# A change to a kernel

A Trainium2 kernel in raw Bass. Each change is traced through the code before it is run; then its result is given, and at the end why.

## The inputs

From the reference program:

~~~python
kernel_name = 'mk_flamingo_gated_d2_seqx_r8_f6f84d'
~~~

The reference program's inputs, by name, type and shape:

~~~text
x: float32 [32, 100, 128]
ctx_1024: float32 [32, 1444, 128]
mask_SxS2_bk0: bool [100, 1444]
g_xattn: float32 [2]
g_ffn: float32 [2]
L0_xattn_wq: float32 [128, 128]
L0_xattn_wk: float32 [128, 128]
L0_xattn_wv: float32 [128, 128]
L0_xattn_wo: float32 [128, 128]
L0_xattn_bo: float32 [128]
L0_ffn_ew: float32 [6, 3]
L0_ffn_act_w: float32 [6]
L0_ffn_We: float32 [20, 128, 128]
L0_ffn_be: float32 [20, 128]
L0_ffn_Wq: float32 [6, 128, 128]
L0_ffn_Wk: float32 [6, 128, 128]
L0_ffn_Wv: float32 [6, 128, 128]
L0_ffn_Wo: float32 [6, 128, 128]
L0_ffn_ln_g: float32 [128]
L0_ffn_ln_b: float32 [128]
L1_xattn_Wq: float32 [128, 128]
L1_xattn_Wk: float32 [128, 128]
L1_xattn_Wv: float32 [128, 128]
L1_xattn_Wo: float32 [128, 128]
L1_ffn_ln1_g: float32 [128]
L1_ffn_ln1_b: float32 [128]
L1_ffn_ln2_g: float32 [128]
L1_ffn_ln2_b: float32 [128]
L1_ffn_w_qkv: float32 [128, 384]
L1_ffn_w_o: float32 [128, 128]
L1_ffn_w_gate: float32 [128, 8]
L1_ffn_w1: float32 [8, 128, 512]
L1_ffn_b1: float32 [8, 512]
L1_ffn_w2: float32 [8, 512, 128]
L1_ffn_b2: float32 [8, 128]
~~~

## The kernel

This version passes the check below. Parts that the changes do not touch are left out, as marked.

~~~python
from contextlib import ExitStack
import concourse.bass as bass
from concourse import mybir
F32 = mybir.dt.float32
BF16 = mybir.dt.bfloat16
U8 = mybir.dt.uint8
ALU = mybir.AluOpType
ACT = mybir.ActivationFunctionType
AX_X = mybir.AxisListType.X
B, S, D = 32, 100, 128
SK = 1444
P = 128
# ... lines 13 to 92 left out
            @block.gpsimd
            def _(pool):
                k = 0
                def link(ins):
                    nonlocal k
                    k += 1
                    ins.then_inc(sem["ident"], 1)
                    pool.wait_ge(sem["ident"], k)
                link(pool.memset(sh.ident[:, :], 0.0))
                link(pool.memset(sh.ident_bf[:, :], 0.0))
                link(pool.memset(sh.minus_half[:, :], -0.5))
                link(pool.memset(sh.head16[:, :], 1.0))
                link(pool.memset(sh.head8[:, :], 1.0))
                link(pool.memset(alternate[:, :, :], 0.0))
                for m in (sh.ident, sh.ident_bf):
                    link(pool.affine_select(out=m[:, :], in_=m[:, :], compare_op=ALU.not_equal, fill=1.0, base=0,
                                            pattern=[[-1, P]], channel_multiplier=1))
                link(pool.affine_select(out=alternate[:, :, :], in_=alternate[:, :, :], compare_op=ALU.not_equal,
                                        fill=1.0, base=0, pattern=[[-1, 2], [-2, P // 2]], channel_multiplier=1))
                for m, heads in ((sh.head16, 16), (sh.head8, 8)):
                    size = P // heads
                    link(pool.affine_select(out=m[:, :], in_=m[:, :], compare_op=ALU.is_ge, fill=0.0, base=0,
                                            pattern=[[-size, heads]], channel_multiplier=1))
                    link(pool.affine_select(out=m[:, :], in_=m[:, :], compare_op=ALU.is_ge, fill=0.0, base=size - 1,
                                            pattern=[[size, heads]], channel_multiplier=-1))
            @block.scalar
            def _(act):
                for n, name in enumerate(("g_xattn", "g_ffn")):
                    act.dma_start(g[:, 2 * n:2 * n + 2], A[name].partition_broadcast(P)).then_inc(sem["g"], 16)
                act.wait_ge(sem["g"], 32)
                nc.scalar.activation(sh.tanh_g[:, :], g[:, :], ACT.Tanh).then_inc(sem["g"], 1)
                for i in range(2):
                    act.wait_ge(sem["tp"], i + 1)
                    nc.scalar.copy(sh.cross_w[:, 4 * i:4 * i + 4, :], ps[i][:, :, :]).then_inc(sem["cp"], 1)
            @block.tensor
            def _(pe):
                pe.wait_ge(sem["loaded"], 128)
                pe.wait_ge(sem["ident"], 13)
                for i in range(2):
                    for j in range(4):
                        mm = nc.tensor.transpose(ps[i][:, j, :], raw[:, 4 * i + j, :], sh.ident[:, :])
                    mm.then_inc(sem["tp"], 1)
            @block.vector
            def _(dve):
                dve.wait_ge(sem["x_loaded"], 16)
                dve.wait_ge(sem["cp"], 2)
                dve.wait_ge(sem["g"], 33)
                dve.wait_ge(sem["ident"], 13)
                nc.vector.tensor_reduce(sh.side[:, :], sh.head16[:, :].rearrange("p (a t) -> p t a", t=2), AX_X, ALU.add
                                        ).then_inc(sem["g"], 1)
                nc.vector.tensor_reduce(sh.row_side[:, :], alternate[:, :, :], AX_X, ALU.add).then_inc(sem["g"], 1)
                dve.wait_ge(sem["g"], 35)
    return sh
PRODUCTS = ((0, 0), (0, 1), (1, 0), (0, 2), (2, 0), (1, 1))
PAIR = 2 * XD
PAIRS = XH // 2
SPLIT = len(PRODUCTS) * PAIR
FOLD = SPLIT + 6
def after(eng, sem, value):
    if not isinstance(value, int) or value > 0:
        eng.wait_ge(sem, value)
class Turn:
    def __init__(self, n, third, r):
        self.n, self.third, self.r = n, third, r
    def plus(self, d):
        return Turn(self.n + d, self.third + (self.r + d) // 3, (self.r + d) % 3)
def cross_attention(nc, ctx, sh, A, layer):
    SCALE = float(XD) ** -0.5
    masked = layer == 1
    wqT, wkT, wvT, woT = (sh.cross_w[:, 4 * layer + n, :] for n in range(4))
# ... lines 163 to 169 stand in the diff
    c = ExitStack()
    with c:
        def sb(name, shape, dt=F32):
            return c.enter_context(nc.sbuf_tensor(f"x{layer}_{name}", shape, dt))
        def dram(name, shape):
            return [nc.dram_tensor(f"x{layer}_{name}{r}", shape, BF16).ap() for r in range(3)]
        def sem(name):
            return ctx.enter_context(nc.semaphore(f"x{layer}_{name}"))
        ctx_raw = sb("ctx_raw", [P, CH, D])
        ctxT = sb("ctxT", [D, SK])
        k_parts = sb("k_parts", [D, 3, SK], BF16)
        k_rest = sb("k_rest", [D, SK])
        k_st = [sb(f"k_st{r}", [P, PAIRS, SK], BF16) for r in range(3)]
        v = [sb(f"v{r}", [P, CH, XH, XD + 1]) for r in range(3)]
        xn, xnT = sb("xn", [S, D]), sb("xnT", [D, S])
        q_parts, q_rest = sb("q_parts", [D, 3, S], BF16), sb("q_rest", [D, S])
        q_par = sb("q_par", [D, 3, 2, S], BF16)
        q_st = [sb(f"q_st{r}", [P, PAIRS, 2 * S], BF16) for r in range(3)]
        max_parts = sb("max_parts", [S, XH, len(COLS)])
        neg_max, rest = sb("neg_max", [S, XH]), sb("rest", [S, 2, XH])
        parts = sb("parts", [S, PAIRS, 3, 2], BF16)
        probs = [sb(f"probs{r}", [P, 4 * S]) for r in range(4)]
        oT = sb("oT", [P, 4 * S])
        rden, o_n, o_nT = sb("rden", [S, XH]), sb("o_n", [S, D]), sb("o_nT", [D, S])
        ln = LayerNorm(c, nc, f"x{layer}_ln", S, sh.minus_half, 1)
        bo = None if masked else sb("bo", [S, D])
        if masked:
            mask_raw = sb("mask_raw", [S, SK], U8)
            mask_q = sb("mask_q", [S, SK], BF16)
            mask_k = sb("mask_k", [P, CH, S], BF16)
        k_dram, q_dram = dram("k_dram", [D, 3, SK]), dram("q_dram", [D, 3, 2 * S])
        def bank(name):
            return c.enter_context(nc.psum_tensor(f"x{layer}_{name}", [P, 512], F32))
        max_ps = [bank(f"max_ps{r}") for r in range(2)]
        exp_ps = [bank(f"exp_ps{r}") for r in range(3)]
        o_ps, prep_ps, misc = bank("o_ps"), bank("prep_ps"), bank("misc")
        ctx_in = sem("ctx_in")
        prep_mm = sem("prep_mm")
        prep_out = sem("prep_out")
        rest_out = sem("rest_out")
        mid_out = sem("mid_out")
        low_out = sem("low_out")
        q_out = sem("q_out")
        max_placed = sem("max_placed")
        k_written = [sem(f"k_written{r}") for r in range(3)]
        q_written = [sem(f"q_written{r}") for r in range(3)]
        k_in = [sem(f"k_in{r}") for r in range(3)]
        q_in = [sem(f"q_in{r}") for r in range(3)]
        max_mm = sem("max_mm")
        max_out = sem("max_out")
        exp_mm = sem("exp_mm")
        exp_out = sem("exp_out")
        pv_mm = sem("pv_mm")
        o_out = sem("o_out")
        xn_out = sem("xn_out")
        parts_out = sem("parts_out")
        pe_misc = sem("pe_misc")
        dve_misc = sem("dve_misc")
        chain_sems = [sem(n) for n in ("norm_chain", "query_chain", "max_chain", "out_chain")]
        var_ready = sem("var_ready")
        rstd_ready = sem("rstd_ready")
        once, first_in = sem("once"), sem("first_in")
        ones_in = sem("ones_in")
        ONCE = 14 if masked else 13
        HEAD = 1 if masked else 0
        class Steps:
            def __init__(self, b):
                n = b.n
                known = isinstance(n, int)
                self.k = HEAD + 5 + n * MISC - (0 if known and n == 0 else 3)
                if known and n > B - 2:
                    self.k -= 2 * (n - (B - 2))
                if known and n > B - 1:
                    self.k -= (n - (B - 1))
            def next(self):
                self.k = self.k + 1
                return self.k - 1
        def turns(eng, body):
            body(Turn(0, 0, 0))
            with eng.Fori(0, (B - 5) // 3) as i:
                for t in range(3):
                    body(Turn(i * 3 + 1 + t, i + (1 + t) // 3, (1 + t) % 3))
            for n in range(B - 4, B):
                body(Turn(n, n // 3, n % 3))
        def there(b, n):
            return not isinstance(b.n, int) or b.n + n < B
        max_at = [[k for k in range(MAXES) if k * MAX_SLOTS // MAXES == s] for s in range(SLOTS)]
        with nc.Block() as block:
            @block.sync
            def _(sp):
                if masked:
                    sp.dma_start(mask_raw[:, :], A["mask_SxS2_bk0"]).then_inc(first_in, 16)
                else:
                    sp.dma_start(bo[:, :], A["L0_xattn_bo"].partition_broadcast(S)).then_inc(first_in, 16)
                def load_ctx(n):
                    sp.dma_start(ctx_raw[:, 0:CH - 1, :], A["ctx_1024"][n, 0:BODY, :].rearrange("(p c) d -> p c d", p=P)
                                 ).then_inc(ctx_in, 16)
                    sp.dma_start(ctx_raw[0:LASTK, CH - 1, :], A["ctx_1024"][n, BODY:SK, :]).then_inc(ctx_in, 16)
                def stack(b, source, through, written, dst, landed, part_of):
                    r = b.r
                    sp.dma_start(through[r], source).then_inc(written[r], 16)
                    sp.wait_ge(written[r], (b.third + 1) * 16)
                    for j, pr in enumerate(PRODUCTS):
                        sp.dma_start(dst[r][PAIR * j:PAIR * j + PAIR, :, :],
                                     through[r][:, pr[part_of], :].rearrange("(p r) n -> r p n", r=PAIR)
                                     ).then_inc(landed[r], 16)
                def stack_q(b):
                    sp.wait_ge(q_out, b.n + 1)
                    after(sp, exp_mm, (b.n - 2) * SLOTS)
                    stack(b, q_par[:, :, :, :].rearrange("d a t q -> d a (t q)"), q_dram, q_written, q_st, q_in, 0)
                def stack_k(b):
                    sp.wait_ge(low_out, (b.n + 1) * 3)
                    stack(b, k_parts[:, :, :], k_dram, k_written, k_st, k_in, 1)
                def turn(b):
                    if there(b, 3):
# ... lines 285 to 292 stand in the diff
                    sp.dma_start(k_st[r][SPLIT:FOLD, :, :], k_st[0][SPLIT:FOLD, :, :]).then_inc(ones_in, 16)
                for n in range(2):
                    sp.wait_ge(prep_out, n * PREP + 3)
                    load_ctx(n + 1)
                    stack_q(Turn(n, 0, n))
                    stack_k(Turn(n, 0, n))
                turns(sp, turn)
            @block.gpsimd
            def _(pool):
                def low(b):
                    for j, (c0, n) in enumerate(COLS):
                        pool.wait_ge(mid_out, b.n * 3 + j + 1)
                        nc.gpsimd.tensor_tensor(k_parts[:, 2, c0:c0 + n], k_rest[:, c0:c0 + n], k_parts[:, 1, c0:c0 + n],
                                                ALU.subtract).then_inc(low_out, 1)
                def root(b):
                    pool.wait_ge(var_ready, b.n + 1)
                    ln.inverse_root(nc).then_inc(rstd_ready, 1)
                def turn(b):
                    if there(b, 2):
                        low(b.plus(2))
                        root(b.plus(2))
                for n in range(2):
                    root(Turn(n, 0, n))
                    low(Turn(n, 0, n))
                turns(pool, turn)
            @block.tensor
            def _(pe):
                pe.sem_inc(pv_mm, 4)
                def prep(b, m):
                    j = m % 3
                    c0, n = COLS[j]
                    if m <= 3 or m >= 7:
                        after(pe, prep_out, b.n * PREP + m)
                    if 4 <= m <= 6:
                        pe.wait_ge(rest_out, b.n * 3 + m - 3)
                    if m == 0:
                        pe.wait_ge(ctx_in, (b.n + 1) * 32)
                    if m < 3:
                        for ch in range(4 * j, 4 * j + 4):
                            k = chunk_keys(ch)
                            mm = nc.tensor.transpose(prep_ps[:, (ch % 4) * P:(ch % 4) * P + k], ctx_raw[0:k, ch, :],
                                                     sh.ident[0:k, 0:k])
                    elif m < 6:
                        mm = nc.tensor.matmul(prep_ps[:, 0:n], wkT, ctxT[:, c0:c0 + n], start=True, stop=True)
                    else:
                        for ch in range(4 * j, 4 * j + 4):
                            k = chunk_keys(ch)
                            mm = nc.tensor.matmul(prep_ps[0:k, (ch % 4) * P:(ch % 4) * P + P],
                                                  ctxT[:, ch * P:ch * P + k], wvT, start=True, stop=True)
                    mm.then_inc(prep_mm, 1)
                def xn_transpose(b, step):
                    after(pe, dve_misc, step)
                    pe.wait_ge(xn_out, b.n + 1)
                    nc.tensor.transpose(misc[:, 0:S], xn[:, :], sh.ident[0:S, 0:S]).then_inc(pe_misc, 1)
                def q_product(b, step):
                    pe.wait_ge(dve_misc, step)
                    nc.tensor.matmul(misc[:, 0:S], wqT, xnT[:, :], start=True, stop=True).then_inc(pe_misc, 1)
                def max_piece(b, i):
                    h, j = i // len(COLS), i % len(COLS)
                    c0, n = COLS[j]
                    if i == 0:
                        pe.wait_ge(k_in[b.r], (b.third + 1) * 96)
                        pe.wait_ge(q_in[b.r], (b.third + 1) * 96)
                    after(pe, max_out, b.n * MAXES + i - 1)
                    out = max_ps[i % 2][0:S, 0:n]
                    if masked:
                        nc.tensor.matmul(out, sh.ident_bf[0:S, 0:S], mask_q[:, c0:c0 + n], start=True, stop=False)
                    nc.tensor.matmul(out, q_st[b.r][0:SPLIT, h // 2, (h % 2) * S:(h % 2) * S + S],
                                     k_st[b.r][0:SPLIT, h // 2, c0:c0 + n], start=not masked, stop=True).then_inc(max_mm, 1)
                def turn_parts(b, step):
                    pe.wait_ge(parts_out, b.n + 1)
                    pe.wait_ge(dve_misc, step)
                    pe.wait_ge(prep_out, (b.n + 2) * PREP if there(b, 1) else B * PREP)
                    for pair in range(PAIRS):
                        bank, place = (misc, prep_ps)[pair // 4], pair % 4 * S
                        mm = nc.tensor.matmul(bank[SPLIT:FOLD, place:place + S], parts[:, pair, :, :].rearrange("q a t -> q (a t)"),
                                              sh.ident_bf[0:S, 0:S], start=True, stop=True)
                    mm.then_inc(pe_misc, 1)
                def exp_piece(b, i):
                    ch, k = i // 4, chunk_keys(i // 4)
                    if i == 0:
                        pe.wait_ge(max_placed, (b.n + 1) * 2)
                    after(pe, exp_out, b.n * SLOTS + i - 2)
                    out = exp_ps[i % 3][0:k, 0:4 * S]
                    if masked:
                        nc.tensor.matmul(out.rearrange("k (h q) -> k h q", h=4), sh.ident_bf[:, 0:k],
                                         mask_k[:, ch, :].unsqueeze(1).to_broadcast([P, 4, S]),
                                         start=True, stop=False, skip_group_check=True)
                    for t in range(2):
                        pair = 2 * (i % 4) + t
                        mm = nc.tensor.matmul(out[:, t * 2 * S:(t + 1) * 2 * S], k_st[b.r][0:FOLD, pair, ch * P:ch * P + k],
                                              q_st[b.r][0:FOLD, pair, :], start=not masked and t == 0, stop=True,
                                              skip_group_check=True)
                    mm.then_inc(exp_mm, 1)
                def values(b, i):
                    ch = i // 4
                    pe.wait_ge(exp_out, b.n * SLOTS + i + 1)
                    if i == 0:
                        after(pe, o_out, b.n)
                    for t in range(2):
                        pair = 2 * (i % 4) + t
                        tile, half = pair % 4, pair // 4
                        mm = nc.tensor.matmul(o_ps[32 * tile:32 * tile + 2 * (XD + 1), half * 2 * S:(half + 1) * 2 * S],
                                              v[b.r][:, ch, 2 * pair:2 * pair + 2, :].rearrange("k h d -> k (h d)"),
                                              probs[i % 4][:, t * 2 * S:(t + 1) * 2 * S], start=(ch == 0 and half == 0),
                                              stop=(ch == CH - 1), skip_group_check=True)
                    mm.then_inc(pv_mm, 1)
                def out_transpose(b, step):
                    pe.wait_ge(dve_misc, step)
                    pe.wait_ge(o_out, b.n + 1)
                    for t in range(4):
                        mm = nc.tensor.transpose(misc[0:S, t * P:t * P + P], oT[:, t * S:t * S + S], sh.ident[:, :])
                    mm.then_inc(pe_misc, 1)
                def out_back(step):
                    pe.wait_ge(dve_misc, step)
                    nc.tensor.transpose(misc[:, 0:S], o_n[:, :], sh.ident[0:S, 0:S]).then_inc(pe_misc, 1)
                def out_product(step):
                    pe.wait_ge(dve_misc, step)
                    nc.tensor.matmul(misc[0:S, 0:D], o_nT[:, :], woT, start=True, stop=True).then_inc(pe_misc, 1)
                def turn(b):
                    steps = Steps(b)
                    for s in range(SLOTS):
                        exp_piece(b, s)
                        if s >= 2:
                            values(b, s - 2)
                        if there(b, 1):
                            for k in max_at[s]:
                                max_piece(b.plus(1), k)
                        if not isinstance(b.n, int) or b.n > 0:
                            if s == 3:
                                out_transpose(b.plus(-1), steps.next())
                            if s == 6:
                                out_back(steps.next())
# ... lines 426 to 433 stand in the diff
                                q_product(b.plus(2), steps.next())
                        if there(b, 1) and s == MAX_SLOTS + 3:
                            turn_parts(b.plus(1), steps.next())
                    values(b, SLOTS - 2)
                    values(b, SLOTS - 1)
                if masked:
                    pe.wait_ge(once, ONCE)
                    whole, side = misc[:, :].bitcast(BF16), prep_ps[:, :].bitcast(BF16)
                    for ch in range(CH):
                        k = chunk_keys(ch)
                        dst = whole[0:k, ch * S:ch * S + S] if ch < 10 else side[0:k, (ch - 10) * S:(ch - 10) * S + S]
                        mm = nc.tensor.transpose(dst, mask_q[:, ch * P:ch * P + k], sh.ident_bf[0:S, 0:S])
                    mm.then_inc(pe_misc, 1)
                    pe.wait_ge(dve_misc, 1)
                for n in range(2):
                    b = Turn(n, 0, n)
                    xn_transpose(b, HEAD + 2 * n)
                    q_product(b, HEAD + 2 * n + 1)
                    for m in range(PREP):
                        prep(b, m)
                b = Turn(0, 0, 0)
                for k in range(MAXES):
                    max_piece(b, k)
                turn_parts(b, HEAD + 4)
                pe.wait_ge(once, ONCE)
                pe.wait_ge(ones_in, 32)
                turns(pe, turn)
                steps = Steps(Turn(B, 0, 0))
                out_transpose(Turn(B - 1, 0, 0), steps.next())
                out_back(steps.next())
                out_product(steps.next())
            @block.scalar
            def _(act):
                def prep(b, m):
                    j = m % 3
                    c0, n = COLS[j]
                    act.wait_ge(prep_mm, b.n * PREP + m + 1)
                    if m < 3:
                        ins = nc.scalar.copy(ctxT[:, c0:c0 + n], prep_ps[:, 0:n])
                    elif m < 6:
                        if m == 3 and (not isinstance(b.n, int) or b.n > 0):
                            before = b.plus(-1)
                            act.wait_ge(k_written[before.r], (before.third + 1) * 16)
                        ins = nc.scalar.copy(k_parts[:, 0, c0:c0 + n], prep_ps[:, 0:n])
                    else:
                        if m == 6:
                            after(act, pv_mm, (b.n - 2) * SLOTS + 4 if not isinstance(b.n, int) or b.n > 2 else 0)
                        chunks = 4 if j < 2 else 3
                        ins = nc.scalar.copy(v[b.r][:, 4 * j:4 * j + chunks, :, 0:XD].rearrange("k c h d -> k (c h) d"),
                                             prep_ps[:, 0:chunks * P].rearrange("k (c d) -> k c d", d=XD))
                        if chunks < 4:
                            ins = nc.scalar.copy(v[b.r][0:LASTK, CH - 1, :, 0:XD],
                                                 prep_ps[0:LASTK, chunks * P:4 * P].rearrange("k (h d) -> k h d", d=XD))
                    ins.then_inc(prep_out, 1)
                def middle(b, j):
                    c0, n = COLS[j]
                    act.wait_ge(rest_out, b.n * 3 + j + 1)
                    nc.scalar.copy(k_parts[:, 1, c0:c0 + n], k_rest[:, c0:c0 + n]).then_inc(mid_out, 1)
                def place_max(b, step):
                    act.wait_ge(pe_misc, step + 1)
                    for t in range(2):
                        ins = nc.scalar.mul(q_st[b.r][SPLIT:FOLD, 4:8, t * S:t * S + S],
                                            prep_ps[SPLIT:FOLD, 0:4 * S].rearrange("a (p q) -> a p q", p=4),
                                            sh.row_side[SPLIT:FOLD, t:t + 1])
                    ins.then_inc(max_placed, 1)
                def exponentials(b, i):
                    k = chunk_keys(i // 4)
                    act.wait_ge(pv_mm, b.n * SLOTS + i + 1)
                    act.wait_ge(exp_mm, b.n * SLOTS + i + 1)
                    nc.scalar.activation(probs[i % 4][0:k, :], exp_ps[i % 3][0:k, 0:4 * S], ACT.Exp, scale=SCALE
                                         ).then_inc(exp_out, 1)
                def turn(b):
                    place_step = Steps(b).k + (3 if not isinstance(b.n, int) or b.n > 0 else 0) + (2 if there(b, 2) else 0)
                    for s in range(SLOTS):
                        exponentials(b, s)
# ... lines 509 to 518 stand in the diff
                    for m in range(PREP):
                        prep(b, m)
                        if 4 <= m <= 6:
                            middle(b, m - 4)
                place_max(Turn(0, 0, 0), HEAD + 4)
                turns(act, turn)
            @block.vector
            def _(dve):
                nc.vector.memset(o_ps[:, :], 0.0).then_inc(once, 1)
                nc.vector.memset(misc[:, :], 0.0).then_inc(once, 1)
                for r in range(3):
                    nc.vector.memset(v[r][:, 0:CH - 1, :, XD:XD + 1], 1.0).then_inc(once, 1)
                    nc.vector.memset(v[r][:, CH - 1, :, :], 0.0).then_inc(once, 1)
                if masked:
                    nc.vector.memset(mask_k[:, CH - 1, :], 0.0).then_inc(once, 1)
                    dve.wait_ge(once, 9)
                else:
                    dve.wait_ge(once, 8)
                for r in range(3):
                    nc.vector.memset(v[r][0:LASTK, CH - 1, :, XD:XD + 1], 1.0).then_inc(once, 1)
                nc.vector.memset(k_st[0][SPLIT:FOLD, :, :], 1.0).then_inc(once, 1)
                dve.wait_ge(first_in, 16)
                if masked:
                    nc.vector.tensor_scalar(mask_q[:, 0:BODY].rearrange("q (c p) -> q c p", p=P),
                                            mask_raw[:, 0:BODY].rearrange("q (p c) -> q c p", p=P),
                                            0.0, NEG, ALU.is_equal, ALU.mult)
                    nc.vector.tensor_scalar(mask_q[:, BODY:SK], mask_raw[:, BODY:SK], 0.0, NEG, ALU.is_equal, ALU.mult
                                            ).then_inc(once, 1)
                    dve.wait_ge(pe_misc, 1)
                    nc.vector.tensor_copy(mask_k[:, 0:10, :].rearrange("k c q -> k (c q)"), misc[:, :].bitcast(BF16)[:, 0:10 * S])
                    side = prep_ps[:, :].bitcast(BF16)
                    nc.vector.tensor_copy(mask_k[:, 10, :], side[:, 0:S])
                    nc.vector.tensor_copy(mask_k[0:LASTK, 11, :], side[0:LASTK, S:2 * S]).then_inc(dve_misc, 1)
                else:
                    nc.vector.tensor_scalar(bo[:, :], bo[:, :], tanh_g, None, ALU.mult).then_inc(once, 1)
                dve.wait_ge(once, ONCE)
                chains = {n: Chain(dve, c_sem, per) for n, (c_sem, per) in
                          dict(norm=(chain_sems[0], 4), query=(chain_sems[1], 4), top=(chain_sems[2], 7),
                               out=(chain_sems[3], 3 if masked else 4)).items()}
                def maximum(b, i):
                    h, j = i // len(COLS), i % len(COLS)
                    dve.wait_ge(max_mm, b.n * MAXES + i + 1)
                    nc.vector.tensor_reduce(max_parts[:, h, j:j + 1], max_ps[i % 2][0:S, 0:COLS[j][1]], AX_X, ALU.max
                                            ).then_inc(max_out, 1)
                def split_max(b):
                    chain = chains["top"]
                    chain.begin(b.n)
                    dve.wait_ge(max_out, (b.n + 1) * MAXES)
                    chain.link(nc.vector.tensor_reduce(neg_max[:, :], max_parts[:, :, :], AX_X, ALU.max))
                    chain.link(nc.vector.tensor_scalar(neg_max[:, :], neg_max[:, :], NEG / 2, -1.0, ALU.max, ALU.mult))
                    def by_pairs(ap):
                        return ap.rearrange("q (p t) -> q p t", t=2)
                    chain.link(nc.vector.tensor_copy(parts[:, :, 0, :], by_pairs(neg_max[:, :])))
                    chain.link(nc.vector.tensor_tensor(by_pairs(rest[:, 0, :]), by_pairs(neg_max[:, :]), parts[:, :, 0, :], ALU.subtract))
                    chain.link(nc.vector.tensor_copy(parts[:, :, 1, :], by_pairs(rest[:, 0, :])))
                    chain.link(nc.vector.tensor_tensor(by_pairs(rest[:, 1, :]), by_pairs(rest[:, 0, :]), parts[:, :, 1, :], ALU.subtract))
                    chain.link(nc.vector.tensor_copy(parts[:, :, 2, :], by_pairs(rest[:, 1, :])))
                    nc.vector.sem_inc(parts_out, 1)
                    chain.end()
                def place_max(b, step):
                    dve.wait_ge(pe_misc, step + 1)
                    shape = [FOLD - SPLIT, 4, 2, S]
                    nc.vector.tensor_tensor(q_st[b.r][SPLIT:FOLD, 0:4, :].rearrange("a p (t q) -> a p t q", t=2),
                                            misc[SPLIT:FOLD, 0:4 * S].rearrange("a (p q) -> a p q", p=4).unsqueeze(2).to_broadcast(shape),
                                            sh.row_side[SPLIT:FOLD, :].unsqueeze(1).unsqueeze(3).to_broadcast(shape), ALU.mult
                                            ).then_inc(dve_misc, 1)
                    dve.wait_ge(dve_misc, step + 1)
                    nc.vector.sem_inc(max_placed, 1)
                def norm_begin(b):
                    chains["norm"].begin(b.n)
                    norm_stats(chains["norm"], nc, sh.x[:, bass.ds(b.n, 1), :], ln, LN_EPS, var_ready)
# ... lines 590 to 596 left out
                    dve.wait_ge(pe_misc, step + 1)
                    nc.vector.tensor_copy(xnT[:, :], misc[:, 0:S]).then_inc(dve_misc, 1)
                def split_q(b, step):
                    chain = chains["query"]
                    chain.begin(b.n)
                    dve.wait_ge(pe_misc, step + 1)
                    chain.link(nc.vector.tensor_copy(q_parts[:, 0, :], misc[:, 0:S]))
                    nc.vector.tensor_tensor(q_rest[:, :], misc[:, 0:S], q_parts[:, 0, :], ALU.subtract).then_inc(dve_misc, 1)
                    dve.wait_ge(dve_misc, step + 1)
                    chain.link(nc.vector.tensor_copy(q_parts[:, 1, :], q_rest[:, :]))
                    chain.link(nc.vector.tensor_tensor(q_parts[:, 2, :], q_rest[:, :], q_parts[:, 1, :], ALU.subtract))
                    if not isinstance(b.n, int) or b.n > 0:
                        before = b.plus(-1)
                        dve.wait_ge(q_written[before.r], (before.third + 1) * 16)
                    chain.link(nc.vector.tensor_tensor(q_par[:, :, :, :], q_parts[:, :, :].unsqueeze(2).to_broadcast([D, 3, 2, S]),
                                                       sh.side[:, :].unsqueeze(1).unsqueeze(3).to_broadcast([D, 3, 2, S]), ALU.mult))
                    nc.vector.sem_inc(q_out, 1)
                    chain.end()
                def k_less_high(b, j):
                    c0, n = COLS[j]
                    dve.wait_ge(prep_out, b.n * PREP + 3 + j + 1)
                    after(dve, low_out, b.n * 3)
                    nc.vector.tensor_tensor(k_rest[:, c0:c0 + n], prep_ps[:, 0:n], k_parts[:, 0, c0:c0 + n], ALU.subtract
                                            ).then_inc(rest_out, 1)
                def out_sums(b):
                    dve.wait_ge(pv_mm, (b.n + 1) * SLOTS + 4)
                    nc.vector.tensor_copy(oT[:, :], o_ps[:, 0:4 * S]).then_inc(o_out, 1)
                def out_divide(b, step):
                    chain = chains["out"]
                    chain.begin(b.n)
                    dve.wait_ge(pe_misc, step + 1)
                    m = misc[0:S, :].rearrange("q (a t j d) -> q a t j d", a=2, t=2, j=4)
                    r = rden[:, :].rearrange("q (a j t) -> q a t j", a=2, t=2)
                    o = o_n[:, :].rearrange("q (a j t d) -> q a t j d", a=2, t=2, d=XD)
                    for t in range(2):
                        chain.count(nc.vector.tensor_scalar(r[:, :, t, :], m[:, :, t, :, t * (XD + 1) + XD], 1e-9, None, ALU.max))
                    chain.wait()
                    chain.link(nc.vector.reciprocal(rden[:, :], rden[:, :]))
                    for t in range(2):
                        ins = nc.vector.tensor_tensor(o[:, :, t, :, :], m[:, :, t, :, t * (XD + 1):t * (XD + 1) + XD],
                                                      r[:, :, t, :].unsqueeze(3).to_broadcast([S, 2, 4, XD]), ALU.mult)
                    ins.then_inc(dve_misc, 1)
                def out_copy(step):
                    dve.wait_ge(pe_misc, step + 1)
                    nc.vector.tensor_copy(o_nT[:, :], misc[:, 0:S]).then_inc(dve_misc, 1)
                def out_add(b, step):
                    dve.wait_ge(pe_misc, step + 1)
                    ins = nc.vector.scalar_tensor_tensor(sh.x[:, b.n, :], misc[0:S, 0:D], tanh_g, sh.x[:, b.n, :],
                                                         ALU.mult, ALU.add)
                    if not masked:
                        chains["out"].link(ins)
                        ins = nc.vector.tensor_tensor(sh.x[:, b.n, :], sh.x[:, b.n, :], bo[:, :], ALU.add)
                    ins.then_inc(dve_misc, 1)
                    chains["out"].end()
                def turn(b):
                    steps = Steps(b)
                    first, second, third = steps.k, steps.k + 1, steps.k + 2
                    ended = not isinstance(b.n, int) or b.n > 0
                    if ended:
                        out_sums(b.plus(-1))
                        steps.k = steps.k + 3
                    for s in range(SLOTS):
                        if there(b, 1):
                            for k in max_at[s]:
                                maximum(b.plus(1), k)
                        if ended:
                            if s == 4:
                                out_divide(b.plus(-1), first)
                            if s == 7:
                                out_copy(second)
# ... lines 667 to 677 stand in the diff
                            if s == 23:
                                split_q(b.plus(2), steps.next())
                        if there(b, 1) and s == MAX_SLOTS:
                            split_max(b.plus(1))
                        if there(b, 1) and s == MAX_SLOTS + 3:
                            place_max(b.plus(1), steps.next())
                for n in range(2):
                    b = Turn(n, 0, n)
                    norm_begin(b)
                    norm_end(b)
                    copy_xnT(HEAD + 2 * n)
                    split_q(b, HEAD + 2 * n + 1)
                    for j in range(3):
                        k_less_high(b, j)
                b = Turn(0, 0, 0)
                for k in range(MAXES):
                    maximum(b, k)
                split_max(b)
                place_max(b, HEAD + 4)
                turns(dve, turn)
                last = Turn(B - 1, 0, 0)
                steps = Steps(Turn(B, 0, 0))
                out_sums(last)
                out_divide(last, steps.next())
                out_copy(steps.next())
                out_add(last, steps.next())
GB = 4
GT = GB * S
GROUPS = B // GB
UH = 4
def ffn0_edges():
    nodes, first = [], 0
    for c in range(6):
        n = min(c + 1, 5)
        source = c - n
        nodes.append(((c - 1, source, source + n // 2), (first + n - 1, first, first + n // 2)))
        first += n
    return nodes
class At:
    def __init__(self, n, pair, k):
        self.n, self.pair, self.k = n, pair, k
        self.node, self.slot = k // 2, k % 2
        self.group = pair * 2 + self.slot
    def plus(self, d):
        return At(self.n + d, self.pair + (self.k + d) // 12, (self.k + d) % 12)
def cell_ffn(nc, ctx, sh, A):
    NODES = ffn0_edges()
    NN = len(NODES)
    HEADS, SIZE = 8, D // 8
    SCALE = float(SIZE) ** -0.5
    UNITS = 2 * GB
    TOTAL = GROUPS * NN
    tanh_g = sh.tanh_g[0:S, 2:3]
    FIRST0, NEXT0 = ("tokens", "Wo", "query", "Wq"), ("Wo", "query", "Wq")
    FIRST1, NEXT1 = ("key", "Wk", "last", "value", "Wv"), ("key", "Wk", "value", "Wv")
    def count(a, what, first, later):
        if isinstance(a.n, int) and a.n >= TOTAL:
            return (GROUPS // 2) * (2 * len(first) + 10 * len(later)) + a.n - TOTAL
        names = first if a.k < 2 else later
        ahead = a.k * len(first) if a.k < 2 else 2 * len(first) + (a.k - 2) * len(later)
        return a.pair * (2 * len(first) + 10 * len(later)) + ahead + names.index(what)
    def count0(a, what):
        return count(a, what, FIRST0, NEXT0)
    def count1(a, what):
        return count(a, what, FIRST1, NEXT1)
    def known(a):
        return isinstance(a.n, int)
    def prepares(a):
        return not known(a) or a.n < TOTAL
    def finishes(a):
        return not known(a) or a.n >= 2
    c = ExitStack()
    with c:
        def sb(name, shape, dt=F32):
# ... lines 752 to 1135 left out
    def plus(self, d):
        return Group(self.n + d, self.pair + (self.slot + d) // 2, (self.slot + d) % 2)
# ... lines 1138 to 1186 left out
        before = sb("before", [S, E, E])
# ... lines 1188 to 1696 left out
~~~

## The check

Each version is built for the chip and then run in the instruction-level simulator with its race detector on. The run must end, and the outputs must be finite and agree with the reference within bounds. A version can fail by a data race, a semaphore race, a deadlock, NaN or inf, wrong values, a read of memory that it has not written, or a refusal by the build. The simulator fills memory that was never written with NaN and refuses most reads of bytes that still belong to an earlier tile.

## Change 1, to the kernel above

~~~diff
--- before.py
+++ after.py
@@ -163,7 +163,7 @@
     tanh_g = sh.tanh_g[0:S, layer:layer + 1]
     MAXES = XH * len(COLS)
     SLOTS = 4 * CH
-    MAX_SLOTS = 38 if not masked else 40
+    MAX_SLOTS = 42
     PREP = 9
     MISC = 6
     BODY = (CH - 1) * P
@@ -285,8 +285,8 @@
                         sp.wait_ge(prep_out, (b.n + 2) * PREP + 3)
                         load_ctx(b.n + 3)
                     if there(b, 2):
+                        stack_k(b.plus(2))
                         stack_q(b.plus(2))
-                        stack_k(b.plus(2))
                 load_ctx(0)
                 sp.wait_ge(once, ONCE - 1)
                 for r in range(1, 3):
@@ -426,8 +426,8 @@
                             if s == 9:
                                 out_product(steps.next())
                         if there(b, 2):
-                            if s % 2 == 0 and s < 2 * PREP:
-                                prep(b.plus(2), s // 2)
+                            if s % 3 == 0 and s < 3 * PREP:
+                                prep(b.plus(2), s // 3)
                             if s == 19:
                                 xn_transpose(b.plus(2), steps.next())
                             if s == 22:
@@ -509,10 +509,10 @@
                         if there(b, 1) and s == MAX_SLOTS + 3:
                             place_max(b.plus(1), place_step)
                         if there(b, 2):
-                            if s % 2 == 0 and s < 2 * PREP:
-                                prep(b.plus(2), s // 2)
-                            if s in (8, 10, 12):
-                                middle(b.plus(2), (s - 8) // 2)
+                            if s % 3 == 0 and s < 3 * PREP:
+                                prep(b.plus(2), s // 3)
+                            if s in (11, 14, 17):
+                                middle(b.plus(2), (s - 11) // 3)
                 act.wait_ge(once, ONCE)
                 for n in range(2):
                     b = Turn(n, 0, n)
@@ -667,11 +667,11 @@
                             if s == 10:
                                 out_add(b.plus(-1), third)
                         if there(b, 2):
-                            if s in (6, 8, 10):
-                                k_less_high(b.plus(2), (s - 6) // 2)
+                            if s in (10, 13, 16):
+                                k_less_high(b.plus(2), (s - 10) // 3)
+                            if s == 12:
+                                norm_begin(b.plus(2))
                             if s == 14:
-                                norm_begin(b.plus(2))
-                            if s == 17:
                                 norm_end(b.plus(2))
                             if s == 20:
                                 copy_xnT(steps.next())
~~~

### Trace

1. The diff, hunk by hunk.
 - `MAX_SLOTS` goes from 38/40 to 42. This moves `max_at`, `split_max` (slot 42), and `turn_parts` and both `place_max` (slot 45); they touch `max_ps`, `misc`, `prep_ps`, `q_st`.
 - On sync, `stack_k(b.plus(2))` now precedes `stack_q(b.plus(2))`: `k_dram`, `k_st`, semaphores `low_out`, `q_out`, `exp_mm`.
 - On tensor, `prep(b.plus(2), m)` goes from s = 2m to s = 3m: `prep_ps`, `prep_mm`.
 - On scalar, `prep` likewise moves to s = 3m, and `middle` from 8, 10, 12 to 11, 14, 17: `prep_out`, `mid_out`.
 - On vector, `k_less_high` moves from 6, 8, 10 to 10, 13, 16, `norm_begin` from 14 to 12, `norm_end` from 17 to 14: `rest_out`, `var_ready`, and what `norm_end` consumes.

2. MAX_SLOTS. `XH` = 16 heads and three column pieces give MAXES = 48; CH = 12 gives SLOTS = 48. The last piece, k = 47, falls at 47*42//48 = 41. `split_max` at s = 42 waits `max_out` for all 48, and by then the vector queue has issued all of them. `turn_parts` at s = 45 is below 48 and so still runs. The misc step order (out at 3, 6, 9; `xn_transpose` 19; `q_product` 22; `turn_parts` 45) is the same on tensor, and vector takes its steps in the same order. This closes.

3. Does `turn_parts` collide with prep in `prep_ps`? It waits `prep_out` at `(b.n + 2) * PREP`. The last prep, m = 8, is at s = 24 on tensor and scalar, far before 45. The next turn's `prep` m = 0 comes after `exp_piece(b, 0)`, which waits `max_placed >= (b.n + 1) * 2`, so scalar's read of `prep_ps` in `place_max` has finished. Closed by that wait.

4. The swap on sync. Before, `after(sp, exp_mm, (b.n - 2) * SLOTS)` in `stack_q` also stood in front of the writes of `k_st`. Can `stack_k` now overwrite `k_st[r]` while an earlier turn still reads it? In turn n it writes the tile of n+2, last read by the exp products of n-1. `stack_k` waits `low_out >= (n + 3) * 3`. Those increments come from pool after `mid_out`, which scalar raises in `middle` at s = 11 or later of turn n, behind `act.wait_ge(exp_mm, b.n * SLOTS + i + 1)` with b.n = n. That value exceeds n*48, so the products of n-1 had completed. The chain orders the write; the suspicion closes.

5. The tensor/scalar/vector prep handshake in turn 0 (preparing block 2). Scalar prep m = 3 at s = 9 raises `prep_out` to 22. Vector's `k_less_high` j = 0 at s = 10 waits 2*9+3+0+1 = 22, and raises `rest_out` to 7. Tensor prep m = 4 at s = 12 waits `rest_out >= 7`, and scalar `middle` j = 0 at s = 11 waits 7. For j = 1: scalar prep 4 at s = 12, vector at s = 13 waits 23, raises 8; tensor prep 5 at s = 15 and `middle` at s = 14 wait 8. For j = 2: scalar prep 5 at s = 15, vector at s = 16 raises 9; tensor prep 6 at s = 18 and `middle` at s = 17 wait 9. Taken without the norm, each wait is met by an earlier slot.

6. The norm moves. `norm_begin` at s = 12 passes `var_ready` into `norm_stats`; pool's `root` waits `var_ready >= b.n + 1` and raises `rstd_ready`. Who consumes `rstd_ready`? No printed line waits on it; the body of `norm_end` lies in the left-out lines 590 to 596. `root` computes `ln.inverse_root(nc)` on pool, and `norm_end` on vector is what finishes the normalization before `copy_xnT`. The semaphore exists for that hand-over, and the other queues are printed with no such wait. So `norm_end` of block n needs `rstd_ready >= n + 1`, as far as the printed lines determine it.

7. When does pool raise it? Pool's turn reads `low(b.plus(2))` and then `root(b.plus(2))`. `low` is a loop over all three pieces, each behind `pool.wait_ge(mid_out, b.n * 3 + j + 1)`. In turn 0, b.n = 2: it waits 7, 8 and 9. Only then can pool reach `root`. The prologue is the other way round: `root(Turn(n, 0, n))` and then `low`, which matches vector's prologue of `norm_begin`, `norm_end`, `copy_xnT`, `split_q` and then `k_less_high`. The order in pool's turn was not changed by the diff.

8. Follow the vector queue in turn 0. s = 10: `k_less_high` j = 0, `rest_out` = 7. s = 12: `norm_begin`, `var_ready` reaches 3. s = 13: j = 1, `rest_out` = 8. s = 14: `norm_end` waits `rstd_ready >= 3`; the prologue has supplied 2.
 Scalar: `middle` j = 0 and j = 1 bring `mid_out` to 8. `middle` j = 2 at s = 17 waits `rest_out >= 9`, which only vector's j = 2 at s = 16 gives.
 Pool: `low` has passed 7 and 8 and waits `mid_out >= 9`; `root` is behind it.
 So vector at s = 14 waits for pool's `root`, pool waits for scalar's third `middle`, scalar waits for vector's s = 16. The cycle is complete and depends on no timing.

9. Was the same cycle open before? There the three `k_less_high` sat at 6, 8, 10 and `norm_end` at 17, so all three pieces preceded it on vector; `mid_out` could reach 9, `low` finish and `root` run. The change puts `norm_end` at 14 between j = 1 and j = 2, which is the difference that matters.

10. Remaining places. Scalar's prep m = 3 waits `k_written` of the previous block, which sync raised in its previous turn, or in the prologue for turn 0. The `v` write at m = 6 keeps its `pv_mm` wait. Neither offers an earlier failure, and no new operand, dtype or buffer appears for the build to reject.

11. Weighing. The swap on sync is ordered through `low_out`, and the wider prep spacing works by itself. The fault met first is the three-queue cycle in the first turn of layer 0, certain on every schedule provided that the hidden `norm_end` waits for `rstd_ready`, the only place left for that wait. The forecast is a hang.

Verdict before the run: it deadlocks (chance of passing: 4 in 100).

### Result

The version deadlocked.

~~~text
DeadlockException: Deadlock detected!
simulate(): machine quiescent with 44 timeline(s) still parked — deadlock:
  core 0 I-12468: parked on SemWait { wait: SyncWait { sync_type: semaphore, id: 141, ant_name: Some("x0_rstd_ready"), wait_mode: sem_ge_imm, wait_value: Some(3), wait_reg: None }, receive_overhead_ns: 7 }
  core 0 I-197: parked on SemWait { wait: SyncWait { sync_type: semaphore, id: 111, ant_name: Some("x0_low_out"), wait_mode: sem_ge_imm, wait_value: Some(9), wait_reg: None }, receive_overhead_ns: 0 }
  core 0 I-501: parked on SemWait { wait: SyncWait { sync_type: semaphore, id: 110, ant_name: Some("x0_mid_out"), wait_mode: sem_ge_imm, wait_value: Some(9), wait_reg: None }, receive_overhead_ns: 35 }
[cut]
~~~

## Trying a fix

Step 8 found this cycle: `x0_rstd_ready` parked at 3 and `x0_mid_out` at 9 are its vector and pool waits; `x0_low_out` at 9 is sync's `stack_k`. The message is cut. Pool must run `root` before `low`, which keeps the new `norm_end` slot.

~~~diff
--- before.py
+++ after.py
@@ -310,6 +310,6 @@
                 def turn(b):
                     if there(b, 2):
+                        root(b.plus(2))
                         low(b.plus(2))
-                        root(b.plus(2))
                 for n in range(2):
                     root(Turn(n, 0, n))
~~~

`root` now needs only `var_ready`, raised at slot 12, so `norm_end` can pass slot 14 and vector reaches its third `k_less_high`. `low` still waits on `mid_out` and nothing before `norm_begin` needs this turn's `low_out`. Counts and buffers stay the same. The remaining risk is a race in the hidden norm code, or one from the sync swap or wider spacing that the hang hid; both looked ordered. Chance of passing: 90 in 100.

The patched version passed the check.

The pass confirms the cycle was the only fault the check met. That `root` waits only on `var_ready` is read from its printed line; the body of `inverse_root` is left out. That `norm_begin` raises `var_ready` at slot 12 is inferred from its call of `norm_stats`, whose body is also left out. The patch cures the fault and keeps the whole change, giving up a start of `low` before `norm_begin`. Moving `norm_end` behind vector's slot 16 would also serve. No run tested the sync swap alone, and the patched version was not run on a chip.

## Why change 1 failed

The rule comes from the code and the message: each engine's queue is in program order, and a wait stops all that follows it. Before the change, vector's three `k_less_high` stood in front of `norm_end`, which protected pool's order of `low` before `root`.

A chip would hang too: the waits are in the program, and the hang page of the Trainium skill names an unsatisfiable set of semaphore waits as a cause.

The trace in hindsight. The forecast of the trace was right. Steps 7 and 8 decided it: pool's `low` before `root`, and `norm_end` between the second and third `k_less_high`.

Step 6 inferred from the printed lines that the wait on `rstd_ready` stands in the left-out `norm_end`. The message shows such a wait, and the pass of the patched version, which only lets `root` run earlier on pool, agrees with that place. Step 2's counts of 48 also rest on left-out `XH`, `COLS` and `CH`, though `chunks` and the bank shapes fit them.

Step 4 holds: the last three increments that bring `low_out` to `(n + 3) * 3` belong to block n+2 and follow scalar's `middle` in turn n; the prologue's `low` for blocks 0 and 1 supplies only the first six. The patched version keeps the sync swap, so the check does not object to it there.

To carry over. When work is moved between slots of an in-order queue, check each moved wait against every increment still later on that queue, following the chain through the other engines in their own program order.
